# A change to a kernel

A Trainium2 kernel in Tile for eight cores. Each change is traced through the code before it is run; then its result is given, and at the end why.

## The reference

~~~python
import numpy as np
import jax
import jax.numpy as jnp
def _softmax(x, axis=-1):
    return jax.nn.softmax(x, axis=axis)
def _gelu(x):
    return jax.nn.gelu(x, approximate=True)
def _silu(x):
    return jax.nn.silu(x)
def _sigmoid(x):
    return jax.nn.sigmoid(x)
def _layernorm(x, axis=-1, eps=1e-05):
    m = jnp.mean(x, axis=axis, keepdims=True)
    v = jnp.var(x, axis=axis, keepdims=True)
    return (x - m) / jnp.sqrt(v + eps)
def _scatter_add(tgt, idx, src, axis=0):
    return tgt.at[idx].add(src)
def _segment_sum(src, seg, n):
    return jax.ops.segment_sum(src, seg, n)
kernel_name = 'mk_recurrent_d1_jaxref_r8_11203b'
def setup_float32(seed: int=0):
    np.random.seed(seed)
    _w = jnp.asarray
    def _L0_attn_setup():
        import jax, jax.numpy as jnp
        import numpy as np
        B, S, E, H = (2, 256, 512, 32)
        D = E // H
        ROPE_BASE = 10000.0
        MASK_VAL = -66504.0
        def _rope(x, cos, sin):
            x1, x2 = jnp.split(x, 2, axis=-1)
            return jnp.concatenate([x1 * cos - x2 * sin, x2 * cos + x1 * sin], axis=-1)
        key = jax.random.key(0)
        k1, k2, k3, k4, k5 = jax.random.split(key, 5)
        return {'hidden_states': jax.random.normal(k1, (B, S, E), dtype=jnp.float32), 'qkv_w': jax.random.normal(k2, (E, 3 * E), dtype=jnp.float32) * 0.02, 'qkv_b': jax.random.normal(k3, (3 * E,), dtype=jnp.float32) * 0.02, 'out_w': jax.random.normal(k4, (E, E), dtype=jnp.float32) * 0.02, 'out_b': jax.random.normal(k5, (E,), dtype=jnp.float32) * 0.02}
    _L0_attn_in = _L0_attn_setup()
    def _L0_ffn_setup():
        import jax, jax.numpy as jnp
        import numpy as np
        LORA_SCALE = 16.0 / jnp.sqrt(16.0)
        TOP_K = 2
        key = jax.random.key(0)
        k1, k2, k3, k4 = jax.random.split(key, 4)
        B_, S, D, O, E, R = (4, 256, 512, 512, 4, 16)
        x = jax.random.normal(k1, (B_, S, D), dtype=jnp.float32)
        router_w = jax.random.normal(k2, (E, D), dtype=jnp.float32) * 0.02
        A = jax.random.normal(k3, (E, R, D), dtype=jnp.float32) * 0.02
        B = jax.random.normal(k4, (O,), dtype=jnp.float32)
        B = jax.random.normal(k4, (E, O, R), dtype=jnp.float32) * 0.02
        return {'x': x, 'router_w': router_w, 'A': A, 'B': B}
    _L0_ffn_in = _L0_ffn_setup()
    _d = {'L0_attn_hidden_states': _L0_attn_in['hidden_states'], 'L0_attn_qkv_w': _L0_attn_in['qkv_w'], 'L0_attn_qkv_b': _L0_attn_in['qkv_b'], 'L0_attn_out_w': _L0_attn_in['out_w'], 'L0_attn_out_b': _L0_attn_in['out_b'], 'L0_ffn_router_w': _L0_ffn_in['router_w'], 'L0_ffn_A': _L0_ffn_in['A'], 'L0_ffn_B': _L0_ffn_in['B']}
    _x0 = _d['L0_attn_hidden_states']
    _d['L0_attn_hidden_states'] = jax.random.normal(jax.random.fold_in(jax.random.key(0), 1), (4, 256, 512), dtype=_x0.dtype)
    del _x0
    return _d
def reference_float32(L0_attn_hidden_states, L0_attn_qkv_w, L0_attn_qkv_b, L0_attn_out_w, L0_attn_out_b, L0_ffn_router_w, L0_ffn_A, L0_ffn_B):
    def _L0_attn_ref(hidden_states, qkv_w, qkv_b, out_w, out_b):
        import jax, jax.numpy as jnp
        import numpy as np
        B, S, E, H = (2, 256, 512, 32)
        D = E // H
        ROPE_BASE = 10000.0
        MASK_VAL = -66504.0
        def _rope(x, cos, sin):
            x1, x2 = jnp.split(x, 2, axis=-1)
            return jnp.concatenate([x1 * cos - x2 * sin, x2 * cos + x1 * sin], axis=-1)
        b, s, e = hidden_states.shape
        qkv = hidden_states @ qkv_w + qkv_b
        q, k, v = jnp.split(qkv, 3, axis=-1)
        q = q.reshape(b, s, H, D)
        k = k.reshape(b, s, H, D)
        v = v.reshape(b, s, H, D)
        half = D // 2
        inv_freq = 1.0 / ROPE_BASE ** (jnp.arange(0, half, dtype=jnp.float32) / half)
        ang = jnp.arange(s, dtype=jnp.float32)[:, None] * inv_freq[None, :]
        cos = jnp.cos(ang)[None, :, None, :]
        sin = jnp.sin(ang)[None, :, None, :]
        q = _rope(q, cos, sin)
        k = _rope(k, cos, sin)
        scale = 1.0 / jnp.sqrt(jnp.asarray(D, dtype=hidden_states.dtype))
        scores = jnp.einsum('bqhd,bkhd->bhqk', q, k) * scale
        causal = jnp.tril(jnp.ones((s, s), dtype=scores.dtype))
        scores = scores + (1.0 - causal) * MASK_VAL
        probs = jax.nn.softmax(scores, axis=-1)
        ctx = jnp.einsum('bhqk,bkhd->bqhd', probs, v).reshape(b, s, e)
        return ctx @ out_w + out_b
    def _L0_ffn_ref(x, router_w, A, B):
        import jax, jax.numpy as jnp
        import numpy as np
        LORA_SCALE = 16.0 / jnp.sqrt(16.0)
        TOP_K = 2
        D = x.shape[-1]
        flat = x.reshape(-1, D)
        logits = flat @ router_w.T
        topk_vals, topk_idx = jax.lax.top_k(logits, TOP_K)
        sparse = jnp.full_like(logits, -jnp.inf)
        rows = jnp.arange(logits.shape[0])[:, None]
        sparse = sparse.at[rows, topk_idx].set(topk_vals)
        gates = jax.nn.softmax(sparse, axis=-1)
        mid = jnp.einsum('tf,erf->ter', flat, A)
        all_deltas = jnp.einsum('ter,eor->teo', mid, B) * LORA_SCALE
        delta = jnp.einsum('te,teo->to', gates, all_deltas)
        return delta.reshape(*x.shape[:-1], -1)
    x = L0_attn_hidden_states
    xn = _layernorm(x, axis=-1)
    s = _L0_attn_ref(xn, L0_attn_qkv_w, L0_attn_qkv_b, L0_attn_out_w, L0_attn_out_b)
    g = _silu(_L0_ffn_ref(xn, L0_ffn_router_w, L0_ffn_A, L0_ffn_B))
    x = x + s * g
    return x
_drawn_inputs = setup_float32
def setup_float32(seed=0):
    import zlib
    import numpy as np
    out = dict(_drawn_inputs(seed))
    spreads = {}
    factors = {'L0_attn_qkv_w': 8.0,
     'L0_attn_qkv_b': 8.0,
     'L0_attn_out_w': 8.0,
     'L0_attn_out_b': 33.827,
     'L0_ffn_router_w': 8.0,
     'L0_ffn_A': 8.0,
     'L0_ffn_B': 8.0}
    for name, (base, spread) in spreads.items():
        noise = np.random.default_rng([zlib.crc32(name.encode()), seed]).standard_normal(out[name].shape)
        drawn = base * np.exp(spread * noise) if base else spread * noise
        out[name] = jnp.asarray(drawn.astype(out[name].dtype))
    for name, factor in factors.items():
        out[name] = (out[name] * factor).astype(out[name].dtype)
    return out
def setup_inputs():
    return {k: jnp.asarray(v).astype(jnp.bfloat16) for k, v in setup_float32(0).items()}
def reference(**inputs):
    out = reference_float32(**{k: v.astype(jnp.float32) for k, v in inputs.items()})
    return jax.tree.map(lambda v: v.astype(jnp.bfloat16), out)
~~~

## The kernel

This version passes the check below. Lines that stand in the diff are not repeated here, as marked.

~~~python
import numpy as np
import ml_dtypes
# ... lines 3 to 274 stand in the diff
            cc.wait_inc(recv, 16, acquire=[every[:]])
        ev = every[:].rearrange("p (b t) f -> p b t f", t=2)
        ob = out.rearrange("b (blk p) e -> p blk b e", p=64)
        nc.sync.dma_start(out=ob[:, 0, :, :], in_=ev[0:64, :, 0, :])
        nc.scalar.dma_start(out=ob[:, 3, :, :], in_=ev[64:128, :, 0, :])
        nc.sync.dma_start(out=ob[:, 1, :, :], in_=ev[0:64, :, 1, :])
        nc.scalar.dma_start(out=ob[:, 2, :, :], in_=ev[64:128, :, 1, :])
~~~

## The check

Each version is built for the chip and then run in the instruction-level simulator with its race detector on. The run must end, and the outputs must be finite and agree with the reference within bounds. A version can fail by a data race, a semaphore race, a deadlock, NaN or inf, wrong values, a read of memory that it has not written, or a refusal by the build. The simulator fills memory that was never written with NaN and refuses most reads of bytes that still belong to an earlier tile. Tile gives a tile its slot at its first write; tiles of one tag take their slots in the order in which the code first writes them, while other ready work may be reordered; a deadlock over slots is found when the kernel is built.

## Change 1, to the kernel above

~~~diff
--- before.py
+++ after.py
@@ -3,272 +3,304 @@
 import concourse.bass as bass
 import concourse.tile as tile
 from concourse import mybir
+from contextlib import ExitStack
 BF = mybir.dt.bfloat16
 F32 = mybir.dt.float32
 ALU = mybir.AluOpType
 ACT = mybir.ActivationFunctionType
 AX = mybir.AxisListType
+ET = mybir.EngineType
 C_SHIFT = 25.0
 def input_shard_spec():
     return {"L0_attn_hidden_states": (("core_a", "core_b"), None, None)}
+def _bf_as_f32(a):
+    return np.ascontiguousarray(a, dtype=np.float32).astype(ml_dtypes.bfloat16).view(np.float32)
 def _tables():
     inv = 1.0 / 10000.0 ** (np.arange(8) / 8.0)
     ang = np.arange(256)[:, None] * inv[None, :]
     cos, sin = np.cos(ang), np.sin(ang)
     full = np.concatenate([cos, cos, -sin, sin], axis=1).astype(np.float32)
+    p = np.arange(128)
     cst = np.zeros((128, 66), np.float32)
     cst[:, 0:32] = full[:128]
     cst[:, 32:64] = full[128:]
-    p = np.arange(128)
     cst[:, 64] = (p // 16) % 2 == 0
     cst[:, 65] = (p // 16) % 2 == 1
-    own_rope = np.zeros((2, 128, 32), np.float32)
-    mask = np.zeros((2, 128, 128), np.float32)
+    static = np.concatenate([_bf_as_f32(np.eye(128)), cst], axis=1)
+    dyn = []
     k = np.arange(128)[:, None]
+    q = np.arange(64)[None, :]
     for h in range(2):
-        own_rope[h, :64] = full[64 * h:64 * h + 64]
-        own_rope[h, 64:] = full[128 + 64 * (1 - h):128 + 64 * (1 - h) + 64]
-        q = np.arange(64)[None, :]
-        mask[h, :, 0:64] = k <= 64 * h + q
-        mask[h, :, 64:128] = k <= 64 * (1 - h) + q
-    ident = np.eye(128, dtype=np.float32)
-    return cst, own_rope.reshape(256, 32), mask.reshape(256, 128), ident
+        rope = np.concatenate([full[64 * h:64 * h + 64], full[128 + 64 * (1 - h):192 + 64 * (1 - h)]], axis=0)
+        mask = np.concatenate([k <= 64 * h + q, k <= 64 * (1 - h) + q], axis=1).astype(np.float32)
+        dyn.append(np.concatenate([_bf_as_f32(mask), rope], axis=1))
+    return static, np.concatenate(dyn, axis=0)
 def kernel(tc, ins, outs):
     nc = tc.nc
     out = outs[0]
     x = ins["L0_attn_hidden_states"]
-    Wqkv = ins["L0_attn_qkv_w"]
-    bqkv = ins["L0_attn_qkv_b"]
-    Wo = ins["L0_attn_out_w"]
-    bo = ins["L0_attn_out_b"]
-    rw = ins["L0_ffn_router_w"]
-    A = ins["L0_ffn_A"]
-    Bm = ins["L0_ffn_B"]
-    cst_np, own_np, mask_np, id_np = _tables()
-    bf = lambda a: np.ascontiguousarray(a).astype(ml_dtypes.bfloat16)
-    cst_d = nc.inline_tensor(cst_np, name="cst_f32")
-    own_d = nc.inline_tensor(own_np, name="own_rope")
-    mask_d = nc.inline_tensor(bf(mask_np), name="mask_bf")
-    id_d = nc.inline_tensor(bf(id_np), name="ident_bf")
-    from contextlib import ExitStack
+    wv = ins["L0_attn_qkv_w"][:, :].rearrange("(c p) n -> p c n", p=128)
+    static_np, dyn_np = _tables()
+    static_d = nc.inline_tensor(static_np, name="tab_static")
+    dyn_d = nc.inline_tensor(dyn_np, name="tab_dyn")
     with ExitStack() as es:
         sb = es.enter_context(tc.tile_pool(name="sb", bufs=1))
-        ps = es.enter_context(tc.tile_pool(name="ps", bufs=3, space=bass.MemoryType.PSUM))
-        po = es.enter_context(tc.tile_pool(name="po", bufs=2, space=bass.MemoryType.PSUM))
+        ps = es.enter_context(tc.tile_pool(name="ps", bufs=2, space=bass.MemoryType.PSUM))
+        pb = es.enter_context(tc.tile_pool(name="pb", bufs=4, space=bass.MemoryType.PSUM))
         def S2(name):
             return ps.tile([128, 1024], F32, tag="s", name=name)
-        def O1(name, shape, dt):
-            return po.tile(shape, dt, tag="o", name=name)
-        xs = sb.tile([128, 2, 512], BF, name="xs")
+        def B1(name, shape, dt):
+            return pb.tile(shape, dt, tag="b", name=name)
+        def T(shape, dt, name):
+            return sb.tile(shape, dt, name=name)
+        sched = es.enter_context(tc.manual_schedule(engines={ET.PE, ET.Activation, ET.DVE, ET.Pool, ET.SP}))
+        xs = T([128, 2, 512], BF, "xs")
         nc.sync.dma_start(out=xs[:], in_=x[0, :, :].rearrange("(t p) e -> p t e", p=128))
-        ident = sb.tile([128, 128], BF, name="ident")
-        nc.scalar.dma_start(out=ident[:], in_=id_d[:, :])
-        arw = sb.tile([68, 512], BF, name="arw")
-        nc.scalar.dma_start(out=arw[0:64, :], in_=A[:, :, :].rearrange("e r f -> (e r) f"))
-        nc.scalar.dma_start(out=arw[64:68, :], in_=rw[:, :])
-        w = sb.tile([128, 4, 1536], BF, name="w")
-        wv = Wqkv[:, :].rearrange("(c p) n -> p c n", p=128)
-        nc.scalar.dma_start(out=w[:, :, 512:1024], in_=wv[:, :, 512:1024])
-        cst = sb.tile([128, 66], F32, name="cst")
-        nc.scalar.dma_start(out=cst[:], in_=cst_d[:, :])
-        pid = nc.sync.partition_id()
-        h = pid % 2
-        xo = sb.tile([128, 512], BF, name="xo")
-        nc.sync.dma_start(out=xo[0:64, :], in_=x[0, bass.ds(h * 64, 64), :])
-        nc.sync.dma_start(out=xo[64:128, :], in_=x[0, bass.ds(192 - h * 64, 64), :])
-        nc.sync.dma_start(out=w[:, :, 0:512], in_=wv[:, :, 0:512])
-        nc.scalar.dma_start(out=w[:, :, 1024:1536], in_=wv[:, :, 1024:1536])
-        ownr = sb.tile([128, 32], F32, name="ownr")
-        nc.sync.dma_start(out=ownr[:], in_=own_d[bass.ds(h * 128, 128), :])
-        mask = sb.tile([128, 2, 64], BF, name="mask")
-        nc.sync.dma_start(out=mask[:].rearrange("p a b -> p (a b)"), in_=mask_d[bass.ds(h * 128, 128), :])
-        bias = sb.tile([128, 2048], BF, name="bias")
+        stt = T([128, 130], F32, "stt")
+        nc.sync.dma_start(out=stt[:], in_=static_d[:, :])
+        ident = stt[:, 0:64].bitcast(BF)
+        cst = stt[:, 64:130]
+        wk = [T([128, 4, 256], BF, f"wk{i}") for i in range(2)]
+        wq = [T([128, 4, 256], BF, f"wq{i}") for i in range(2)]
+        wvv = T([128, 4, 512], BF, "wvv")
+        wo = T([128, 4, 512], BF, "wo")
+        for i in range(2):
+            nc.sync.dma_start(out=wk[i][:], in_=wv[:, :, 512 + 256 * i:768 + 256 * i])
+            nc.sync.dma_start(out=wq[i][:], in_=wv[:, :, 256 * i:256 * i + 256])
+        nc.sync.dma_start(out=wvv[:], in_=wv[:, :, 1024:1536])
+        nc.sync.dma_start(out=wo[:], in_=ins["L0_attn_out_w"][:, :].rearrange("(c p) n -> p c n", p=128))
+        hP = nc.gpsimd.partition_id() % 2
+        xo = T([128, 512], BF, "xo")
+        nc.gpsimd.dma_start(out=xo[0:64, :], in_=x[0, bass.ds(hP * 64, 64), :])
+        nc.gpsimd.dma_start(out=xo[64:128, :], in_=x[0, bass.ds(192 - hP * 64, 64), :])
+        dyn = T([128, 96], F32, "dyn")
+        nc.gpsimd.dma_start(out=dyn[:], in_=dyn_d[bass.ds(hP * 128, 128), :])
+        mask = dyn[:, 0:64].bitcast(BF).rearrange("p (t q) -> p t q", t=2)
+        ropeq = dyn[:, 64:96]
+        wz = T([128, 512], BF, "wz")
+        nc.vector.memset(wz[:], 0.0)
+        bias = T([128, 2048], BF, "bias")
         nc.vector.memset(bias[:], 0.0)
-        nc.scalar.dma_start(out=bias[0:1, 0:1536], in_=bqkv[:].unsqueeze(0))
-        nc.scalar.dma_start(out=bias[0:1, 1536:2048], in_=bo[:].unsqueeze(0))
-        wo = sb.tile([128, 4, 512], BF, name="wo")
-        nc.sync.dma_start(out=wo[:], in_=Wo[:, :].rearrange("(c p) n -> p c n", p=128))
-        bb = sb.tile([128, 4, 64], BF, name="bb")
-        nc.scalar.dma_start(out=bb[:], in_=Bm[:, :, :].rearrange("e (p c) r -> p e (c r)", p=128))
-        bb2 = sb.tile([128, 4, 4, 16], BF, name="bb2")
-        nc.gpsimd.tensor_copy(out=bb2[:], in_=bb[:].rearrange("p e (c r) -> p c e r", c=4))
-        e0 = sb.tile([128, 128], BF, name="e0")
+        nc.gpsimd.dma_start(out=bias[0:1, 0:1536], in_=ins["L0_attn_qkv_b"][:].unsqueeze(0))
+        nc.gpsimd.dma_start(out=bias[0:1, 1536:2048], in_=ins["L0_attn_out_b"][:].unsqueeze(0))
+        arw = T([68, 512], BF, "arw")
+        nc.gpsimd.dma_start(out=arw[0:64, :], in_=ins["L0_ffn_A"][:, :, :].rearrange("e r f -> (e r) f"))
+        nc.gpsimd.dma_start(out=arw[64:68, :], in_=ins["L0_ffn_router_w"][:, :])
+        bb = T([128, 4, 64], BF, "bb")
+        nc.gpsimd.dma_start(out=bb[:], in_=ins["L0_ffn_B"][:, :, :].rearrange("e (p c) r -> p e (c r)", p=128))
+        hV = nc.vector.partition_id() % 2
+        e0 = T([128, 128], BF, "e0")
         nc.gpsimd.memset(e0[:], 0.0)
         nc.gpsimd.memset(e0[0:1, :], 1.0)
-        ones = sb.tile([128, 128], BF, name="ones")
+        ones = T([128, 128], BF, "ones")
         nc.gpsimd.memset(ones[:], 1.0)
-        vaug = sb.tile([128, 2, 32, 17], BF, name="vaug")
+        vaug = T([128, 2, 32, 17], BF, "vaug")
         nc.gpsimd.memset(vaug[:, :, :, 16:17], 1.0)
-        pt_lo = sb.tile([128, 32, 128], BF, name="pt_lo")
-        pt_hi = sb.tile([128, 32, 128], BF, name="pt_hi")
+        pt_lo = T([128, 32, 128], BF, "pt_lo")
+        pt_hi = T([128, 32, 128], BF, "pt_hi")
         nc.gpsimd.memset(pt_hi[:, :, 0:64], 0.0)
-        shift = sb.tile([128, 1], F32, name="shift")
-        nc.vector.memset(shift[:], -C_SHIFT)
-        warm = sb.tile([128, 1], F32, name="warm")
-        nc.scalar.activation(out=warm[:], in_=shift[:], func=ACT.Exp)
-        mv = sb.tile([128, 3, 2], F32, name="mv")
-        xt3 = [xs[:, 0, :], xs[:, 1, :], xo[:]]
-        rstd = sb.tile([128, 3], F32, name="rstd")
-        veps = sb.tile([128, 3], F32, name="veps")
-        mhalf = sb.tile([128, 2], F32, name="mhalf")
-        nc.gpsimd.memset(mhalf[:], -0.5)
-        for i in range(3):
-            st = sb.tile([128, 6], F32, name=f"st{i}")
-            nc.vector.bn_stats(out=st[:], in_=xt3[i])
-            nc.vector.bn_aggr(out=mv[:, i, :], in_=st[:])
-        for lo, hi in ((0, 2), (2, 3)):
-            nc.gpsimd.tensor_scalar(out=veps[:, lo:hi], in0=mv[:, lo:hi, 1], scalar1=1e-5, scalar2=None, op0=ALU.add)
-            nc.gpsimd.tensor_tensor(out=rstd[:, lo:hi], in0=veps[:, lo:hi], in1=mhalf[:, 0:hi - lo], op=ALU.pow)
-        xn = sb.tile([128, 3, 512], BF, name="xn")
-        for i in range(3):
-            nc.vector.tensor_scalar(out=xn[:, i, :], in0=xt3[i], scalar1=mv[:, i, 0:1], scalar2=rstd[:, i:i + 1],
+        lg = T([128, 8], F32, "lg")
+        nc.vector.memset(lg[:], -3e38)
+        epst = T([128, 2], F32, "epst")
+        nc.vector.memset(epst[:, 0:1], 1e-5)
+        nc.vector.memset(epst[:, 1:2], -C_SHIFT)
+        warm = T([128, 2], F32, "warm")
+        nc.scalar.activation(out=warm[:, 0:1], in_=epst[:, 0:1], func=ACT.Sqrt)
+        wp = B1("warmp", [128, 512], F32)
+        for i in range(11):
+            nc.tensor.matmul(wp[:], lhsT=wz[:, 0:128], rhs=wz[:], start=True, stop=True)
+        mv = T([128, 3, 2], F32, "mv")
+        sd = T([128, 3], F32, "sd")
+        rstd = T([128, 3], F32, "rstd")
+        xn = T([128, 2, 512], BF, "xn")
+        xnT = T([128, 4, 2, 128], BF, "xnT")
+        stats = [T([128, 6], F32, f"st{i}") for i in range(3)]
+        def ln_stats(i, src):
+            nc.vector.bn_stats(out=stats[i][:], in_=src)
+            nc.vector.bn_aggr(out=mv[:, i, :], in_=stats[i][:])
+            nc.scalar.activation(out=sd[:, i:i + 1], in_=mv[:, i, 1:2], func=ACT.Sqrt, bias=epst[:, 0:1])
+        def ln_apply(i):
+            nc.vector.reciprocal(out=rstd[:, i:i + 1], in_=sd[:, i:i + 1])
+            nc.vector.tensor_scalar(out=xn[:, i, :], in0=xs[:, i, :], scalar1=mv[:, i, 0:1], scalar2=rstd[:, i:i + 1],
                                     op0=ALU.subtract, op1=ALU.mult)
-        def transp(src, n, name, eng, rows=128, cols=128):
-            t = O1(name, [128, 4, 128], BF)
-            for c in range(n):
-                nc.tensor.transpose(t[0:cols, c, 0:rows], src(c), ident[0:rows, 0:rows])
+        def transp(srcs, name, rows=128, cols=128):
+            t = B1(name, [128, 4, 128], BF)
+            for c, s in enumerate(srcs):
+                nc.tensor.transpose(t[0:cols, c, 0:rows], s, ident[0:rows, 0:rows])
             return t
-        xnT = sb.tile([128, 4, 3, 128], BF, name="xnT")
-        xoT = sb.tile([128, 4, 128], BF, name="xoT")
-        arT = sb.tile([128, 4, 68], BF, name="arT")
-        bT = sb.tile([64, 512], BF, name="bT")
-        t = transp(lambda c: arw[:, c * 128:(c + 1) * 128], 4, "tar", None, rows=68)
-        nc.vector.tensor_copy(out=arT[:], in_=t[:, :, 0:68])
-        for i in range(3):
-            t = transp(lambda c: xn[:, i, c * 128:(c + 1) * 128], 4, f"txn{i}", None)
+        ln_stats(0, xs[:, 0, :])
+        ln_stats(1, xs[:, 1, :])
+        for i in range(2):
+            ln_apply(i)
+            t = transp([xn[:, i, c * 128:(c + 1) * 128] for c in range(4)], f"txn{i}")
             nc.scalar.copy(out=xnT[:, :, i, :], in_=t[:])
-        t = transp(lambda c: xo[:, c * 128:(c + 1) * 128], 4, "txo", None)
-        nc.vector.tensor_copy(out=xoT[:], in_=t[:])
-        def proj(i, col, name):
-            t = S2(name)
+        xqT = T([128, 4, 128], BF, "xqT")
+        nc.vector.tensor_copy(out=xqT[:, :, 0:64], in_=xnT[:, :, 0, bass.ds(hV * 64, 64)])
+        nc.vector.tensor_copy(out=xqT[:, :, 64:128], in_=xnT[:, :, 1, bass.ds(64 - hV * 64, 64)])
+        ln_stats(2, xo[:])
+        nc.vector.reciprocal(out=rstd[:, 2:3], in_=sd[:, 2:3])
+        nc.scalar.activation(out=warm[:, 1:2], in_=epst[:, 0:1], func=ACT.Exp)
+        KT = [T([128, 2, 256], BF, f"KT{i}") for i in range(2)]
+        QT = [T([128, 2, 2, 128], BF, f"QT{i}") for i in range(2)]
+        def proj(xT, wt, bcol, name):
+            t = B1(name, [128, 512], F32)
             for c in range(4):
-                nc.tensor.matmul(t[:, 0:512], lhsT=xnT[:, c, i, :], rhs=w[:, c, col:col + 512], start=(c == 0), stop=False)
-            nc.tensor.matmul(t[:, 0:512], lhsT=e0[:], rhs=bias[:, col:col + 512], start=False, stop=True)
+                nc.tensor.matmul(t[:, 0:256], lhsT=xT(c), rhs=wt[:, c, :], start=(c == 0), stop=False)
+            nc.tensor.matmul(t[:, 0:256], lhsT=e0[:], rhs=bias[:, bcol:bcol + 256], start=False, stop=True)
             return t
-        KT = sb.tile([128, 4, 2, 128], BF, name="KT")
-        QT = sb.tile([128, 4, 2, 128], BF, name="QT")
         def rope(t, tab, name):
-            cosb = tab[:, 0:16].unsqueeze(1).to_broadcast([128, 32, 16])
-            t1 = sb.tile([128, 32, 16], F32, name=f"t1{name}")
-            t2 = sb.tile([128, 32, 16], F32, name=f"t2{name}")
-            ro = sb.tile([128, 512], BF, name=f"ro{name}")
-            pv = t[:, 0:512].rearrange("p (h d) -> p h d", d=16)
-            nc.vector.tensor_tensor(out=t1[:], in0=pv, in1=cosb, op=ALU.mult)
+            t1 = T([128, 256], F32, f"t1{name}")
+            t2 = T([128, 16, 16], F32, f"t2{name}")
+            ro = T([128, 256], BF, f"ro{name}")
+            pv = t[:, 0:256].rearrange("p (h d) -> p h d", d=16)
+            nc.vector.tensor_tensor(out=t1[:].rearrange("p (h d) -> p h d", d=16), in0=pv,
+                                    in1=tab[:, 0:16].unsqueeze(1).to_broadcast([128, 16, 16]), op=ALU.mult)
             for s in range(2):
-                sinb = tab[:, 16 + 8 * s:24 + 8 * s].unsqueeze(1).to_broadcast([128, 32, 8])
-                nc.vector.tensor_tensor(out=t2[:, :, 8 * s:8 * s + 8], in0=pv[:, :, 8 - 8 * s:16 - 8 * s], in1=sinb, op=ALU.mult)
-            nc.gpsimd.tensor_tensor(out=ro[:], in0=t1[:].rearrange("p h d -> p (h d)"), in1=t2[:].rearrange("p h d -> p (h d)"), op=ALU.add)
+                nc.vector.tensor_tensor(out=t2[:, :, 8 * s:8 * s + 8], in0=pv[:, :, 8 - 8 * s:16 - 8 * s],
+                                        in1=tab[:, 16 + 8 * s:24 + 8 * s].unsqueeze(1).to_broadcast([128, 16, 8]), op=ALU.mult)
+            nc.gpsimd.tensor_tensor(out=ro[:], in0=t1[:], in1=t2[:].rearrange("p h d -> p (h d)"), op=ALU.add)
             return ro
+        ros = []
         for i in range(2):
-            t = proj(i, 512, f"kp{i}")
-            ro = rope(t, cst[:, 32 * i:32 * i + 32], f"k{i}")
-            tt = transp(lambda c: ro[:, c * 128:(c + 1) * 128], 4, f"tk{i}", None)
-            nc.scalar.copy(out=KT[:, :, i, :], in_=tt[:])
-        t = proj(2, 0, "qp")
-        ro = rope(t, ownr[:], "q")
-        tt = transp(lambda c: ro[:, c * 128:(c + 1) * 128], 4, "tq", None)
-        for s in range(2):
-            nc.scalar.activation(out=QT[:, :, s, :], in_=tt[:], func=ACT.Copy, scale=cst[:, 64 + s:65 + s])
-        for i in range(2):
-            t = proj(i, 1024, f"vp{i}")
-            nc.scalar.copy(out=vaug[:, i, :, 0:16], in_=t[:, 0:512].rearrange("p (h d) -> p h d", d=16))
-        for jp in range(2):
-            for gp in range(2):
-                t = S2(f"slo{jp}{gp}")
-                for gi in range(2):
-                    for ji in range(2):
-                        g, j = gp * 2 + gi, jp * 2 + ji
-                        nc.tensor.matmul(t[:, ji * 512 + gi * 256:ji * 512 + gi * 256 + 256],
-                                         lhsT=KT[32 * j:32 * j + 32, g, 0, :],
-                                         rhs=QT[32 * j:32 * j + 32, g, :, :].rearrange("p s q -> p (s q)"),
-                                         start=(gi == 0), stop=True, skip_group_check=True)
-                dst = pt_lo[:].rearrange("p (g j s) q -> p j g (s q)", g=4, j=4, s=2)
-                nc.scalar.activation(out=dst[:, jp * 2:jp * 2 + 2, gp * 2:gp * 2 + 2, :],
-                                     in_=t[:].rearrange("p (j g x) -> p j g x", j=2, g=2),
-                                     func=ACT.Exp, bias=shift[:], scale=0.25)
-                for ji in range(2):
-                    hv = pt_lo[:].rearrange("p (g j s) q -> p j g s q", g=4, j=4, s=2)[:, jp * 2 + ji, gp * 2:gp * 2 + 2, :, 0:64]
-                    mb = mask[:, 0, :].unsqueeze(1).unsqueeze(1).to_broadcast([128, 2, 2, 64])
-                    nc.vector.tensor_tensor(out=hv, in0=hv, in1=mb, op=ALU.mult)
-        for jp in range(2):
-            t = S2(f"shi{jp}")
-            for g in range(4):
+            r = []
+            for tk in range(2):
+                t = proj(lambda c: xnT[:, c, tk, :], wk[i], 512 + 256 * i, f"kp{i}{tk}")
+                r.append(rope(t, cst[:, 32 * tk:32 * tk + 32], f"k{i}{tk}"))
+            t = proj(lambda c: xqT[:, c, :], wq[i], 256 * i, f"qp{i}")
+            r.append(rope(t, ropeq, f"q{i}"))
+            ros.append(r)
+        def v_proj(i):
+            t = B1(f"vp{i}", [128, 512], F32)
+            for c in range(4):
+                nc.tensor.matmul(t[:], lhsT=xnT[:, c, i, :], rhs=wvv[:, c, :], start=(c == 0), stop=False)
+            nc.tensor.matmul(t[:], lhsT=e0[:], rhs=bias[:, 1024:1536], start=False, stop=True)
+            nc.scalar.copy(out=vaug[:, i, :, 0:16], in_=t[:].rearrange("p (h d) -> p h d", d=16))
+        def kq_T(i):
+            t = B1(f"tk{i}", [128, 2, 256], BF)
+            for tk in range(2):
+                for g in range(2):
+                    nc.tensor.transpose(t[:, g, tk * 128:tk * 128 + 128], ros[i][tk][:, g * 128:g * 128 + 128], ident)
+            nc.scalar.copy(out=KT[i][:], in_=t[:])
+            t = B1(f"tq{i}", [128, 2, 256], BF)
+            for g in range(2):
+                nc.tensor.transpose(t[:, g, 0:128], ros[i][2][:, g * 128:g * 128 + 128], ident)
+            for s in range(2):
+                nc.scalar.activation(out=QT[i][:, :, s, :], in_=t[:, :, 0:128], func=ACT.Copy, scale=cst[:, 64 + s:65 + s])
+        def scores_lo(i, jp):
+            t = S2(f"slo{i}{jp}")
+            for gi in range(2):
                 for ji in range(2):
                     j = jp * 2 + ji
-                    nc.tensor.matmul(t[:, ji * 512 + g * 128:ji * 512 + g * 128 + 128],
-                                     lhsT=KT[32 * j:32 * j + 32, g, 1, :],
-                                     rhs=QT[32 * j:32 * j + 32, g, :, 64:128],
-                                     start=(g == 0), stop=True, skip_group_check=True)
+                    nc.tensor.matmul(t[:, ji * 512 + gi * 256:ji * 512 + gi * 256 + 256],
+                                     lhsT=KT[i][32 * j:32 * j + 32, gi, 0:128],
+                                     rhs=QT[i][32 * j:32 * j + 32, gi, :, :].rearrange("p s q -> p (s q)"),
+                                     start=(gi == 0), stop=True, skip_group_check=True)
+            v = pt_lo[:].rearrange("p (g j s) q -> p j g (s q)", g=4, j=4, s=2)[:, jp * 2:jp * 2 + 2, i * 2:i * 2 + 2, :]
+            nc.scalar.activation(out=v, in_=t[:].rearrange("p (j g x) -> p j g x", j=2, g=2), func=ACT.Exp,
+                                 bias=epst[:, 1:2], scale=0.25)
             for ji in range(2):
-                j = jp * 2 + ji
-                hv = pt_hi[:].rearrange("p (g j s) q -> p j g s q", g=4, j=4, s=2)[:, j, :, :, 64:128]
-                nc.scalar.activation(out=hv, in_=t[:, ji * 512:ji * 512 + 512].rearrange("p (g s x) -> p g s x", g=4, s=2),
-                                     func=ACT.Exp, bias=shift[:], scale=0.25)
-                mb = mask[:, 1, :].unsqueeze(1).unsqueeze(1).to_broadcast([128, 4, 2, 64])
+                hv = pt_lo[:].rearrange("p (g j s) q -> p j g s q", g=4, j=4, s=2)[:, jp * 2 + ji, i * 2:i * 2 + 2, :, 0:64]
+                mb = mask[:, 0, :].unsqueeze(1).unsqueeze(1).to_broadcast([128, 2, 2, 64])
                 nc.vector.tensor_tensor(out=hv, in0=hv, in1=mb, op=ALU.mult)
-        tb = transp(lambda c: bb2[:, c, :, :].rearrange("p e r -> p (e r)"), 4, "tbb", None, cols=64)
-        nc.vector.tensor_copy(out=bT[:].rearrange("k (p c) -> k c p", c=4), in_=tb[0:64, :, :])
-        f = S2("ffn")
+        def scores_hi(i, jp):
+            t = S2(f"shi{i}{jp}")
+            for gi in range(2):
+                for ji in range(2):
+                    j = jp * 2 + ji
+                    nc.tensor.matmul(t[:, ji * 512 + gi * 128:ji * 512 + gi * 128 + 128],
+                                     lhsT=KT[i][32 * j:32 * j + 32, gi, 128:256],
+                                     rhs=QT[i][32 * j:32 * j + 32, gi, :, 64:128],
+                                     start=(gi == 0), stop=True, skip_group_check=True)
+            for ji in range(2):
+                hv = pt_hi[:].rearrange("p (g j s) q -> p j g s q", g=4, j=4, s=2)[:, jp * 2 + ji, i * 2:i * 2 + 2, :, 64:128]
+                nc.scalar.activation(out=hv, in_=t[:, ji * 512:ji * 512 + 256].rearrange("p (g s q) -> p g s q", g=2, s=2),
+                                     func=ACT.Exp, bias=epst[:, 1:2], scale=0.25)
+                mb = mask[:, 1, :].unsqueeze(1).unsqueeze(1).to_broadcast([128, 2, 2, 64])
+                nc.vector.tensor_tensor(out=hv, in0=hv, in1=mb, op=ALU.mult)
+        ctx = T([128, 32, 16], BF, "ctx")
+        def pv(half):
+            o = B1(f"pv{half}", [128, 16, 17], F32)
+            for hh in range(16):
+                hd = half * 16 + hh
+                nc.tensor.matmul(o[:, hh, :], lhsT=pt_lo[:, hd, :], rhs=vaug[:, 0, hd, :], start=True, stop=False)
+                nc.tensor.matmul(o[:, hh, :], lhsT=pt_hi[:, hd, :], rhs=vaug[:, 1, hd, :], start=False, stop=True)
+            rz = T([128, 16], F32, f"rz{half}")
+            nc.vector.reciprocal(out=rz[:], in_=o[:, :, 16])
+            nc.vector.tensor_tensor(out=ctx[:, half * 16:half * 16 + 16, :], in0=o[:, :, 0:16],
+                                    in1=rz[:].unsqueeze(2).to_broadcast([128, 16, 16]), op=ALU.mult)
+        arT = T([128, 4, 68], BF, "arT")
+        xoT = T([128, 4, 128], BF, "xoT")
+        bT = T([64, 512], BF, "bT")
+        bb2 = T([128, 4, 4, 16], BF, "bb2")
+        nc.gpsimd.tensor_copy(out=bb2[:], in_=bb[:].rearrange("p e (c r) -> p c e r", c=4))
+        v_proj(0)
+        kq_T(0)
+        scores_lo(0, 0)
+        scores_lo(0, 1)
+        kq_T(1)
+        scores_hi(0, 0)
+        scores_hi(0, 1)
+        v_proj(1)
+        scores_lo(1, 0)
+        t = transp([arw[:, c * 128:(c + 1) * 128] for c in range(4)], "tar", rows=68)
+        nc.vector.tensor_copy(out=arT[:], in_=t[:, :, 0:68])
+        t = transp([xo[:, c * 128:(c + 1) * 128] for c in range(4)], "txo")
+        nc.vector.tensor_copy(out=xoT[:], in_=t[:])
+        pv(0)
+        scores_lo(1, 1)
+        f = B1("ffn", [128, 512], F32)
         for c in range(4):
             nc.tensor.matmul(f[:, 0:68], lhsT=xoT[:, c, :], rhs=arT[:, c, :], start=(c == 0), stop=(c == 3))
         for c in range(4):
-            nc.tensor.matmul(f[:, 512:580], lhsT=ones[:], rhs=arT[:, c, :], start=(c == 0), stop=(c == 3))
-        md = sb.tile([128, 68], F32, name="md")
-        nc.vector.tensor_scalar(out=md[:], in0=f[:, 512:580], scalar1=mv[:, 2, 0:1], scalar2=None, op0=ALU.mult)
+            nc.tensor.matmul(f[:, 128:196], lhsT=ones[:], rhs=arT[:, c, :], start=(c == 0), stop=(c == 3))
+        t = transp([bb2[:, c, :, :].rearrange("p e r -> p (e r)") for c in range(4)], "tbb", cols=64)
+        nc.vector.tensor_copy(out=bT[:].rearrange("k (p c) -> k c p", c=4), in_=t[0:64, :, :])
+        md = T([128, 68], F32, "md")
+        nc.vector.tensor_scalar(out=md[:], in0=f[:, 128:196], scalar1=mv[:, 2, 0:1], scalar2=None, op0=ALU.mult)
         nc.vector.tensor_tensor(out=md[:], in0=f[:, 0:68], in1=md[:], op=ALU.subtract)
-        lg = sb.tile([128, 8], F32, name="lg")
-        nc.vector.memset(lg[:], -3e38)
         nc.vector.tensor_scalar(out=lg[:, 0:4], in0=md[:, 64:68], scalar1=rstd[:, 2:3], scalar2=None, op0=ALU.mult)
-        top = sb.tile([128, 8], F32, name="top")
+        top = T([128, 8], F32, "top")
         nc.vector.max(out=top[:], in_=lg[:])
-        dlt = sb.tile([128, 4], F32, name="dlt")
+        dlt = T([128, 4], F32, "dlt")
         nc.vector.tensor_scalar(out=dlt[:], in0=lg[:, 0:4], scalar1=top[:, 0:1], scalar2=None, op0=ALU.subtract)
-        eg = sb.tile([128, 4], F32, name="eg")
+        eg = T([128, 4], F32, "eg")
         nc.scalar.activation(out=eg[:], in_=dlt[:], func=ACT.Exp)
-        sel = sb.tile([128, 4], F32, name="sel")
+        scores_hi(1, 0)
+        sel = T([128, 4], F32, "sel")
         nc.vector.tensor_scalar(out=sel[:], in0=lg[:, 0:4], scalar1=top[:, 1:2], scalar2=None, op0=ALU.is_ge)
         nc.vector.tensor_tensor(out=eg[:], in0=eg[:], in1=sel[:], op=ALU.mult)
-        gs = sb.tile([128, 1], F32, name="gs")
+        gs = T([128, 1], F32, "gs")
         nc.vector.tensor_reduce(out=gs[:], in_=eg[:], axis=AX.X, op=ALU.add)
         nc.vector.reciprocal(out=gs[:], in_=gs[:])
         nc.vector.tensor_scalar(out=gs[:], in0=gs[:], scalar1=rstd[:, 2:3], scalar2=2.0, op0=ALU.mult, op1=ALU.mult)
         nc.vector.tensor_scalar(out=eg[:], in0=eg[:], scalar1=gs[:], scalar2=None, op0=ALU.mult)
-        gm = sb.tile([128, 64], BF, name="gm")
+        gm = T([128, 64], BF, "gm")
         nc.vector.tensor_tensor(out=gm[:].rearrange("p (e r) -> p e r", e=4), in0=md[:, 0:64].rearrange("p (e r) -> p e r", e=4),
                                 in1=eg[:].unsqueeze(2).to_broadcast([128, 4, 16]), op=ALU.mult)
-        tg = O1("tg", [128, 512], BF)
-        nc.tensor.transpose(tg[0:64, 0:128], gm[:], ident[:])
-        gmT = sb.tile([64, 128], BF, name="gmT")
+        scores_hi(1, 1)
+        tg = B1("tg", [128, 512], BF)
+        nc.tensor.transpose(tg[0:64, 0:128], gm[:], ident)
+        gmT = T([64, 128], BF, "gmT")
         nc.vector.tensor_copy(out=gmT[:], in_=tg[0:64, 0:128])
-        dl = S2("delta")
-        nc.tensor.matmul(dl[:, 0:512], lhsT=gmT[:], rhs=bT[:], start=True, stop=True)
-        th = sb.tile([128, 512], F32, name="th")
-        nc.scalar.activation(out=th[:], in_=dl[:, 0:512], func=ACT.Tanh)
-        gate = sb.tile([128, 512], F32, name="gate")
-        nc.vector.scalar_tensor_tensor(out=gate[:], in0=th[:], scalar=1.0, in1=dl[:, 0:512], op0=ALU.add, op1=ALU.mult)
-        ctx = sb.tile([128, 32, 16], BF, name="ctx")
-        for half in range(2):
-            o = O1(f"pv{half}", [128, 16, 17], F32)
-            for hh in range(16):
-                hd = half * 16 + hh
-                nc.tensor.matmul(o[:, hh, :], lhsT=pt_lo[:, hd, :], rhs=vaug[:, 0, hd, :], start=True, stop=False)
-                nc.tensor.matmul(o[:, hh, :], lhsT=pt_hi[:, hd, :], rhs=vaug[:, 1, hd, :], start=False, stop=True)
-            rz = sb.tile([128, 16], F32, name=f"rz{half}")
-            nc.vector.reciprocal(out=rz[:], in_=o[:, :, 16])
-            nc.vector.tensor_tensor(out=ctx[:, half * 16:half * 16 + 16, :], in0=o[:, :, 0:16],
-                                    in1=rz[:].unsqueeze(2).to_broadcast([128, 16, 16]), op=ALU.mult)
-        tt = transp(lambda c: ctx[:].rearrange("p h d -> p (h d)")[:, c * 128:(c + 1) * 128], 4, "tctx", None)
-        ctxT = sb.tile([128, 4, 128], BF, name="ctxT")
-        nc.scalar.copy(out=ctxT[:], in_=tt[:])
-        s = S2("sout")
+        pv(1)
+        dl = B1("delta", [128, 512], F32)
+        nc.tensor.matmul(dl[:], lhsT=gmT[:], rhs=bT[:], start=True, stop=True)
+        th = T([128, 512], F32, "th")
+        nc.scalar.activation(out=th[:], in_=dl[:], func=ACT.Tanh)
+        gate = T([128, 512], F32, "gate")
+        t = transp([ctx[:].rearrange("p h d -> p (h d)")[:, c * 128:(c + 1) * 128] for c in range(4)], "tctx")
+        ctxT = T([128, 4, 128], BF, "ctxT")
+        nc.scalar.copy(out=ctxT[:], in_=t[:])
+        nc.vector.scalar_tensor_tensor(out=gate[:], in0=th[:], scalar=1.0, in1=dl[:], op0=ALU.add, op1=ALU.mult)
+        s = B1("sout", [128, 512], F32)
         for c in range(4):
-            nc.tensor.matmul(s[:, 0:512], lhsT=ctxT[:, c, :], rhs=wo[:, c, :], start=(c == 0), stop=False)
-        nc.tensor.matmul(s[:, 0:512], lhsT=e0[:], rhs=bias[:, 1536:2048], start=False, stop=True)
-        sg = sb.tile([128, 512], BF, name="sg")
-        nc.vector.tensor_tensor(out=sg[:], in0=s[:, 0:512], in1=gate[:], op=ALU.mult)
-        y = sb.tile([128, 512], BF, name="y")
+            nc.tensor.matmul(s[:], lhsT=ctxT[:, c, :], rhs=wo[:, c, :], start=(c == 0), stop=False)
+        nc.tensor.matmul(s[:], lhsT=e0[:], rhs=bias[:, 1536:2048], start=False, stop=True)
+        sg = T([128, 512], BF, "sg")
+        nc.vector.tensor_tensor(out=sg[:], in0=s[:], in1=gate[:], op=ALU.mult)
+        y = T([128, 512], BF, "y")
         nc.vector.tensor_tensor(out=y[:], in0=sg[:], in1=xo[:], op=ALU.add)
-        every = sb.tile([128, 8, 512], BF, name="every")
+        every = T([128, 8, 512], BF, "every")
         with tc.collective(replica_groups=[list(range(8))], shared_outs=[every[:]], sems=1) as cc:
             (recv,) = cc.sems
             cc.remote_dma_broadcast_einops(every[:], y[:], remote_sem=recv, repeat="R p f -> S p R f")
~~~

### Trace

1. Hunks in order:
   - Tables: identity and mask become bf16 bit pairs inside two fp32 tables, `static` and `dyn`.
   - Pools: `ps` has bufs=2 of [128,1024] F32; `pb` has bufs=4 under tag `b`. SBUF tiles now come through helper `T`.
   - `tc.manual_schedule` over PE, ACT, DVE, Pool and SP.
   - Loads: weights move to SP; `xo`, `dyn`, `bias`, `arw`, `bb` move to Pool.
   - Warm-up matmuls into `wp`; layer norm by Sqrt plus reciprocal; `xqT` built from `xnT` through register `hV`.
   - K and Q projections in 256-column halves; `KT`/`QT` per half; scores per (i, jp).
   - `pv(0)` and the router are interleaved with the scores; `ffn` packs two groups into one bank.
   - The tail after the collective is unchanged.

2. Tables. `_bf_as_f32(np.eye(128))` turns 128x128 bf16 into 128x64 fp32; adding 66 gives 130, the width of `stt`. `stt[:, 0:64].bitcast(BF)` is 128 bf16 columns again. The mask is 64 + 64 columns, viewed as 64 fp32, plus 32 for rope: 96, matching `dyn`. Are any packed words NaN? The pairs give 0, 0x3F80, 0x3F800000 and 0x3F803F80, all finite. The DMA is fp32 to fp32, so no cast alters the bits. `dyn_d[bass.ds(hP * 128, 128), :]` picks rows 0 or 128 of 256.

3. PSUM space. `ps`: 4096 bytes is two banks, times 2 gives 4. `pb`: each tile is at most 2048 bytes, one bank, times 4 gives 4. The sum is 8 banks, exactly what the chip has. The largest `b` tiles are [128,512] F32 = 2048 bytes; `pv` uses 16*17*4 = 1088.

4. Can the slots of `b` deadlock under a fixed order? First writes: warmp, txn0, txn1, kp00, kp01, qp0, kp10, kp11, qp1, vp0, tk0, tq0, tk1, tq1, vp1, tar, txo, pv0, ffn, tbb, tg, pv1, delta, tctx, sout. kp01 is fifth and takes warmp's slot; warmp's only accessors are 11 earlier PE matmuls. In the middle, tk0 needs kp10's slot, whose readers are the DVE rope operations already written earlier. At the end, `ffn` is last read by the two `md` lines, before tg. `delta` is last read by `gate`, before sout, with only tctx taken in between. No tile stays live across four later first writes. The `s` tiles are each read before the next-but-one is written. Every dependency points backwards in the code, so per-engine program order closes no cycle.

5. Does Pool block on something late? Its `bias` DMAs wait for the DVE memset, which is second on DVE and waits on nothing. The later `ro` additions wait for DVE rope products, which wait for PE projections; those need weights from SP and `bias`. `dyn` and `xo` precede all this on Pool. The chain ends.

6. Are the queries still the right tokens? Columns 0:64 of `xqT` come from tile 0 at 64h, columns 64:128 from tile 1 at 64-64h, so token 128+64(1-h). `xo` loads rows 64h and 192-64h, the same rows. `ropeq` uses `full[64h:...]` and `full[128+64(1-h):...]`. At h=0 the second offset is 64 and 64+64=128 fits; at h=1 it is 0. Both ACT copies into `xnT` precede these DVE reads, and Tile generates the wait.

7. Layer norm: `sd` = Sqrt(var + `epst[:, 0:1]`), then reciprocal, equal to the former power -0.5. `epst` columns 0 and 1 are both written by memset before use. Statistic 2 now comes from `xo` and feeds only the router: `mv[:, 2, 0:1]` and `rstd[:, 2:3]` are still written before `md`.

8. Projections: `wk[i]` holds columns 512+256i to 768+256i, and bias starts at 512+256*i; `wq[i]` and 256*i agree. Rope runs over 16 heads of 16; `t2` halves 0:8 and 8:16 are both written. `tab[:, 16:24]` is -sin against the upper half, as the reference requires.

9. `kq_T`: transposes write g=0,1 and tk=0,1, filling `t` [128,2,256] wholly before the copy. For `tq` only 0:128 of each g is written and only that is read. `QT` gets s=0 and s=1. Nothing unwritten is read.

10. Scores: at i=0, jp=0, gi=0, ji=0/1 the row tiles 0 and 32 write banks 0 and 1. At gi=1 the same row tile returns to its own bank at columns 256:512 with start false. Does this accumulate stale data? The Trainium skill's PSUM page says a start clears bits over the whole bank, so the second write finds clear bits and overwrites. In `scores_hi` the offsets are 0 and 128, read as 0:256, all written. Each bank sees one row tile per s tile, so the different-row-tile collision cannot form; reuse at jp=1 waits for ACT's read.

11. Head order: hd = 8g + 2j + s, with global g = 2i + gi. Slices `i * 2:i * 2 + 2` of `pt_lo` and `pt_hi` cover heads 0-15 for i=0. `pv(0)` follows both lo and both hi of i=0 and both `v_proj`; `pv(1)` follows all four of i=1. The zero half of `pt_hi` and the ones column of `vaug` come from Pool memsets.

12. `ffn`: does the second group's start at columns 128:196 spoil 0:68? The first group is finished, and the clear touches bits, not data, as that page states. DVE then reads both. Each `md` instruction has one PSUM input, as do `gate` and `sg`, so the limit of one is kept. Pool never names a PSUM tile: its rope addition reads `t1` and `t2` in SBUF.

13. `T` passes only `name`. Could all its tiles share one default tag with bufs=1? The printed call gives each a distinct name, and there is no assigned variable inside the helper; the Trainium skill does not say how the tag is then formed. Distinct names point to distinct slots. `pv` inside `rope` is a local name and does not hide the function.

14. Weighing: no certain fault emerged. The riskiest new access is the register-offset read of `xnT` for `xqT`; it is closed by the order after `nc.scalar.copy(out=xnT[:, :, i, :], in_=t[:])` and by offsets limited to 0 and 64. The remaining doubt is builder behaviour around `manual_schedule` and the helper's tags. The forecast is a pass.

Verdict before the run: it passes the check (chance of passing: 83 in 100).

### Result

The version passed the check.

## Why change 1 passed

A near version produced NaN or inf:

~~~text
concourse.bass_interp.WorkerFailure: Worker process crashed during simulation: 1 (exit code 1), 2 (exit code 1), 3 (exit code 1), 4 (exit code 1), 5 (exit code 1), 6 (exit code 1), 7 (exit code 1), 8 (exit code 1)
Worker 1 raised bass_rust.NonfiniteError: tab_static has 68 nan elements, 0.2043269230769231%
(The other workers' errors are in this exception's `raised`, and on stderr.)
~~~

From that version to this one:

~~~diff
--- before.py
+++ after.py
@@ -14,8 +14,6 @@
 def input_shard_spec():
     return {"L0_attn_hidden_states": (("core_a", "core_b"), None, None)}
-def _bf(a):
-    return np.ascontiguousarray(a, dtype=np.float32).astype(ml_dtypes.bfloat16)
-def _f32_as_bf(a):
-    return np.ascontiguousarray(a, dtype=np.float32).view(ml_dtypes.bfloat16)
+def _bf_as_f32(a):
+    return np.ascontiguousarray(a, dtype=np.float32).astype(ml_dtypes.bfloat16).view(np.float32)
 def _tables():
     inv = 1.0 / 10000.0 ** (np.arange(8) / 8.0)
@@ -29,5 +27,5 @@
     cst[:, 64] = (p // 16) % 2 == 0
     cst[:, 65] = (p // 16) % 2 == 1
-    static = np.concatenate([_bf(np.eye(128)), _f32_as_bf(cst)], axis=1)
+    static = np.concatenate([_bf_as_f32(np.eye(128)), cst], axis=1)
     dyn = []
     k = np.arange(128)[:, None]
@@ -36,5 +34,5 @@
         rope = np.concatenate([full[64 * h:64 * h + 64], full[128 + 64 * (1 - h):192 + 64 * (1 - h)]], axis=0)
         mask = np.concatenate([k <= 64 * h + q, k <= 64 * (1 - h) + q], axis=1).astype(np.float32)
-        dyn.append(np.concatenate([_bf(mask), _f32_as_bf(rope)], axis=1))
+        dyn.append(np.concatenate([_bf_as_f32(mask), rope], axis=1))
     return static, np.concatenate(dyn, axis=0)
 def kernel(tc, ins, outs):
@@ -59,8 +57,8 @@
         xs = T([128, 2, 512], BF, "xs")
         nc.sync.dma_start(out=xs[:], in_=x[0, :, :].rearrange("(t p) e -> p t e", p=128))
-        stt = T([128, 260], BF, "stt")
+        stt = T([128, 130], F32, "stt")
         nc.sync.dma_start(out=stt[:], in_=static_d[:, :])
-        ident = stt[:, 0:128]
-        cst = stt[:, 128:260].bitcast(F32)
+        ident = stt[:, 0:64].bitcast(BF)
+        cst = stt[:, 64:130]
         wk = [T([128, 4, 256], BF, f"wk{i}") for i in range(2)]
         wq = [T([128, 4, 256], BF, f"wq{i}") for i in range(2)]
@@ -76,8 +74,8 @@
         nc.gpsimd.dma_start(out=xo[0:64, :], in_=x[0, bass.ds(hP * 64, 64), :])
         nc.gpsimd.dma_start(out=xo[64:128, :], in_=x[0, bass.ds(192 - hP * 64, 64), :])
-        dyn = T([128, 192], BF, "dyn")
+        dyn = T([128, 96], F32, "dyn")
         nc.gpsimd.dma_start(out=dyn[:], in_=dyn_d[bass.ds(hP * 128, 128), :])
-        mask = dyn[:, 0:128].rearrange("p (t q) -> p t q", t=2)
-        ropeq = dyn[:, 128:192].bitcast(F32)
+        mask = dyn[:, 0:64].bitcast(BF).rearrange("p (t q) -> p t q", t=2)
+        ropeq = dyn[:, 64:96]
         wz = T([128, 512], BF, "wz")
         nc.vector.memset(wz[:], 0.0)
~~~

The change packs two dtypes into one inline table, and that is where it could most easily have broken. The message names the table: what a DMA reads is checked for non-finite elements in the dtype of the view through which it is read, and the DMA reads `static_d[:, :]` with no bitcast, so here in the table's declared dtype.

The near version stored the table as bf16, with `_f32_as_bf(cst)` viewing each fp32 rope value as two bf16 halves. The low 16 bits of an fp32 word are all mantissa bits, and in some values these, read as a bf16, have an all-ones exponent field and a nonzero mantissa, which is a NaN. Hence "tab_static has 68 nan elements": 68 of 128*260 = 33280 is the quoted 0.2043 percent.

This version holds the table as fp32. `_bf_as_f32(np.eye(128))` packs bf16 pairs the other way, and identity and mask hold only 0 and 1, so the words can be only 0, 0x3F80, 0x3F800000 or 0x3F803F80, all finite. `static = np.concatenate([_bf_as_f32(np.eye(128)), cst], axis=1)` leaves the rope values genuine fp32, and `ident = stt[:, 0:64].bitcast(BF)` restores the pairs unchanged after an fp32-to-fp32 DMA.

Slots and banks hold too: four banks for `ps` plus four for `pb` make the eight of PSUM, and no `b` tile outlives four later first writes.

On a chip. No chip run of this version is shown, and a pass in the simulator leaves that open.

The trace in hindsight. The forecast was right. Step 2 decided it: it asked whether packed words could be NaN and listed the four possible patterns, which is what separates this version from the near one.

Step 4's count holds: in its list tk0 is eleventh and kp10 seventh, four tiles apart, and kp10's readers are DVE rope operations written earlier.

Two clauses are false, and neither changes the forecast. Step 7 says that statistic 2 "now comes from `xo`" and "feeds only the router". The old `xt3` already took it from `xo`, and it also reaches the LoRA delta, through `md[:, 0:64]` and through `rstd[:, 2:3]` in `gs`. Step 10 speaks of "reuse at jp=1". With two slots the jp=1 tile does not need the slot of the jp=0 tile before it; a slot comes round again two `s` tiles later, as step 4 says, and that reuse waits for ACT's read.

Step 13 rested on a guess about how the helper's tags are formed; the pass settles that, and step 14's doubt about `manual_schedule` in the simulator.

To carry over. When tables of two dtypes are packed into one inline tensor, check that every element read is finite in the dtype of the view through which it is read, which is the tensor's declared dtype where a DMA reads it with no bitcast: fp32 values viewed as bf16 halves can be NaN, while bf16 zeros and ones paired into fp32 words are finite.
